# First batch chunk run as two 64-row halves, with re-spread embedding gathers and new unit modes for the early periods

A Trainium2 kernel in raw Bass, reviewed for correctness before it was run.

## The reference

~~~python
import numpy as np
import jax
import jax.numpy as jnp
def _softmax(x, axis=-1):
    return jax.nn.softmax(x, axis=axis)
def _gelu(x):
    return jax.nn.gelu(x, approximate=True)
def _silu(x):
    return jax.nn.silu(x)
def _sigmoid(x):
    return jax.nn.sigmoid(x)
def _layernorm(x, axis=-1, eps=1e-05):
    m = jnp.mean(x, axis=axis, keepdims=True)
    v = jnp.var(x, axis=axis, keepdims=True)
    return (x - m) / jnp.sqrt(v + eps)
def _scatter_add(tgt, idx, src, axis=0):
    return tgt.at[idx].add(src)
def _segment_sum(src, seg, n):
    return jax.ops.segment_sum(src, seg, n)
kernel_name = 'mk_dlrm_tower_d1_rec_r8_466c62'
def setup_inputs(seed: int=0):
    np.random.seed(seed)
    _w = jnp.asarray
    def _rec_inputs():
        import jax
        import jax.numpy as jnp
        _tk = jax.random.key(seed)
        dense_ctx = jax.random.normal(jax.random.fold_in(_tk, 190), (512, 16), jnp.float32)
        ids = jnp.stack([jax.random.randint(jax.random.fold_in(_tk, 200 + f), (512,), 0, v, jnp.int32) for f, v in enumerate([125000, 125000, 125000, 1000, 12500, 12500, 1250, 12500, 1250, 1000, 1000, 1000, 12500, 1250, 1250, 1250, 1000, 12500, 12500, 12500, 1250, 1250, 1250, 1250, 1000, 1250, 1250, 1000, 1000, 1250, 1250, 1250])], axis=1)
        tbl_0 = 0.05 * jax.random.normal(jax.random.fold_in(_tk, 500 + 0), (125000, 64), jnp.float32)
        tbl_1 = 0.05 * jax.random.normal(jax.random.fold_in(_tk, 500 + 1), (125000, 64), jnp.float32)
        tbl_2 = 0.05 * jax.random.normal(jax.random.fold_in(_tk, 500 + 2), (125000, 64), jnp.float32)
        tbl_3 = 0.05 * jax.random.normal(jax.random.fold_in(_tk, 500 + 3), (1000, 64), jnp.float32)
        tbl_4 = 0.05 * jax.random.normal(jax.random.fold_in(_tk, 500 + 4), (12500, 64), jnp.float32)
        tbl_5 = 0.05 * jax.random.normal(jax.random.fold_in(_tk, 500 + 5), (12500, 64), jnp.float32)
        tbl_6 = 0.05 * jax.random.normal(jax.random.fold_in(_tk, 500 + 6), (1250, 64), jnp.float32)
        tbl_7 = 0.05 * jax.random.normal(jax.random.fold_in(_tk, 500 + 7), (12500, 64), jnp.float32)
        tbl_8 = 0.05 * jax.random.normal(jax.random.fold_in(_tk, 500 + 8), (1250, 64), jnp.float32)
        tbl_9 = 0.05 * jax.random.normal(jax.random.fold_in(_tk, 500 + 9), (1000, 64), jnp.float32)
        tbl_10 = 0.05 * jax.random.normal(jax.random.fold_in(_tk, 500 + 10), (1000, 64), jnp.float32)
        tbl_11 = 0.05 * jax.random.normal(jax.random.fold_in(_tk, 500 + 11), (1000, 64), jnp.float32)
        tbl_12 = 0.05 * jax.random.normal(jax.random.fold_in(_tk, 500 + 12), (12500, 64), jnp.float32)
        tbl_13 = 0.05 * jax.random.normal(jax.random.fold_in(_tk, 500 + 13), (1250, 64), jnp.float32)
        tbl_14 = 0.05 * jax.random.normal(jax.random.fold_in(_tk, 500 + 14), (1250, 64), jnp.float32)
        tbl_15 = 0.05 * jax.random.normal(jax.random.fold_in(_tk, 500 + 15), (1250, 64), jnp.float32)
        tbl_16 = 0.05 * jax.random.normal(jax.random.fold_in(_tk, 500 + 16), (1000, 64), jnp.float32)
        tbl_17 = 0.05 * jax.random.normal(jax.random.fold_in(_tk, 500 + 17), (12500, 64), jnp.float32)
        tbl_18 = 0.05 * jax.random.normal(jax.random.fold_in(_tk, 500 + 18), (12500, 64), jnp.float32)
        tbl_19 = 0.05 * jax.random.normal(jax.random.fold_in(_tk, 500 + 19), (12500, 64), jnp.float32)
        tbl_20 = 0.05 * jax.random.normal(jax.random.fold_in(_tk, 500 + 20), (1250, 64), jnp.float32)
        tbl_21 = 0.05 * jax.random.normal(jax.random.fold_in(_tk, 500 + 21), (1250, 64), jnp.float32)
        tbl_22 = 0.05 * jax.random.normal(jax.random.fold_in(_tk, 500 + 22), (1250, 64), jnp.float32)
        tbl_23 = 0.05 * jax.random.normal(jax.random.fold_in(_tk, 500 + 23), (1250, 64), jnp.float32)
        tbl_24 = 0.05 * jax.random.normal(jax.random.fold_in(_tk, 500 + 24), (1000, 64), jnp.float32)
        tbl_25 = 0.05 * jax.random.normal(jax.random.fold_in(_tk, 500 + 25), (1250, 64), jnp.float32)
        tbl_26 = 0.05 * jax.random.normal(jax.random.fold_in(_tk, 500 + 26), (1250, 64), jnp.float32)
        tbl_27 = 0.05 * jax.random.normal(jax.random.fold_in(_tk, 500 + 27), (1000, 64), jnp.float32)
        tbl_28 = 0.05 * jax.random.normal(jax.random.fold_in(_tk, 500 + 28), (1000, 64), jnp.float32)
        tbl_29 = 0.05 * jax.random.normal(jax.random.fold_in(_tk, 500 + 29), (1250, 64), jnp.float32)
        tbl_30 = 0.05 * jax.random.normal(jax.random.fold_in(_tk, 500 + 30), (1250, 64), jnp.float32)
        tbl_31 = 0.05 * jax.random.normal(jax.random.fold_in(_tk, 500 + 31), (1250, 64), jnp.float32)
        _rk = jax.random.fold_in(_tk, 7)
        W_top1 = 0.0693375 * jax.random.normal(jax.random.fold_in(_tk, 801), (208, 512), jnp.float32)
        W_top2 = 0.0441942 * jax.random.normal(jax.random.fold_in(_tk, 802), (512, 256), jnp.float32)
        W_top3 = 0.0625 * jax.random.normal(jax.random.fold_in(_tk, 803), (256, 1), jnp.float32)
        b_top1 = jnp.zeros((512,), jnp.float32)
        b_top2 = jnp.zeros((256,), jnp.float32)
        return (dense_ctx, ids, tbl_0, tbl_1, tbl_2, tbl_3, tbl_4, tbl_5, tbl_6, tbl_7, tbl_8, tbl_9, tbl_10, tbl_11, tbl_12, tbl_13, tbl_14, tbl_15, tbl_16, tbl_17, tbl_18, tbl_19, tbl_20, tbl_21, tbl_22, tbl_23, tbl_24, tbl_25, tbl_26, tbl_27, tbl_28, tbl_29, tbl_30, tbl_31, W_top1, b_top1, W_top2, b_top2, W_top3)
    dense_ctx, ids, tbl_0, tbl_1, tbl_2, tbl_3, tbl_4, tbl_5, tbl_6, tbl_7, tbl_8, tbl_9, tbl_10, tbl_11, tbl_12, tbl_13, tbl_14, tbl_15, tbl_16, tbl_17, tbl_18, tbl_19, tbl_20, tbl_21, tbl_22, tbl_23, tbl_24, tbl_25, tbl_26, tbl_27, tbl_28, tbl_29, tbl_30, tbl_31, W_top1, b_top1, W_top2, b_top2, W_top3 = _rec_inputs()
    def _L0_rec_setup():
        import jax, jax.numpy as jnp
        import numpy as np
        FIELD = 32
        DIM = 64
        LAYER_SIZE = (128, 128)
        def _cin(x, weights, biases):
            B, F, D = x.shape
            hidden = x
            finals = []
            n_layers = len(weights)
            for i, (w, b) in enumerate(zip(weights, biases)):
                size = w.shape[0]
                z = jnp.einsum('bhd,bfd->bhfd', hidden, x).reshape(B, hidden.shape[1] * F, D)
                y = jnp.einsum('bcd,oc->bod', z, w) + b[None, :, None]
                y = jax.nn.relu(y)
                if i != n_layers - 1:
                    hidden, direct = (y[:, :size // 2, :], y[:, size // 2:, :])
                else:
                    direct = y
                finals.append(direct)
            return jnp.concatenate(finals, axis=1).sum(-1)
        key = jax.random.key(seed)
        ks = jax.random.split(key, 5)
        B = 512
        x = jax.random.normal(ks[0], (B, FIELD, DIM), dtype=jnp.float32)
        field_nums = [FIELD]
        params = {}
        for i, size in enumerate(LAYER_SIZE):
            in_ch = field_nums[-1] * field_nums[0]
            fan = 1.0 / np.sqrt(in_ch)
            params[f'w{i}'] = jax.random.uniform(ks[1 + 2 * i % 4], (size, in_ch), minval=-fan, maxval=fan, dtype=jnp.float32)
            params[f'b{i}'] = jax.random.uniform(ks[2 + 2 * i % 4], (size,), minval=-fan, maxval=fan, dtype=jnp.float32)
            field_nums.append(size // 2)
        return {'cin_inputs': x, 'w0': params['w0'], 'b0': params['b0'], 'w1': params['w1'], 'b1': params['b1']}
    _L0_rec_all = _L0_rec_setup()
    _L0_rec_in = {k: v for k, v in _L0_rec_all.items() if k in ('w0', 'b0', 'w1', 'b1')}
    del _L0_rec_all
    return {'dense_ctx': dense_ctx, 'ids': ids, 'tbl_0': tbl_0, 'tbl_1': tbl_1, 'tbl_2': tbl_2, 'tbl_3': tbl_3, 'tbl_4': tbl_4, 'tbl_5': tbl_5, 'tbl_6': tbl_6, 'tbl_7': tbl_7, 'tbl_8': tbl_8, 'tbl_9': tbl_9, 'tbl_10': tbl_10, 'tbl_11': tbl_11, 'tbl_12': tbl_12, 'tbl_13': tbl_13, 'tbl_14': tbl_14, 'tbl_15': tbl_15, 'tbl_16': tbl_16, 'tbl_17': tbl_17, 'tbl_18': tbl_18, 'tbl_19': tbl_19, 'tbl_20': tbl_20, 'tbl_21': tbl_21, 'tbl_22': tbl_22, 'tbl_23': tbl_23, 'tbl_24': tbl_24, 'tbl_25': tbl_25, 'tbl_26': tbl_26, 'tbl_27': tbl_27, 'tbl_28': tbl_28, 'tbl_29': tbl_29, 'tbl_30': tbl_30, 'tbl_31': tbl_31, 'W_top1': W_top1, 'b_top1': b_top1, 'W_top2': W_top2, 'b_top2': b_top2, 'W_top3': W_top3, 'L0_rec_w0': _L0_rec_in['w0'], 'L0_rec_b0': _L0_rec_in['b0'], 'L0_rec_w1': _L0_rec_in['w1'], 'L0_rec_b1': _L0_rec_in['b1']}
def reference(dense_ctx, ids, tbl_0, tbl_1, tbl_2, tbl_3, tbl_4, tbl_5, tbl_6, tbl_7, tbl_8, tbl_9, tbl_10, tbl_11, tbl_12, tbl_13, tbl_14, tbl_15, tbl_16, tbl_17, tbl_18, tbl_19, tbl_20, tbl_21, tbl_22, tbl_23, tbl_24, tbl_25, tbl_26, tbl_27, tbl_28, tbl_29, tbl_30, tbl_31, W_top1, b_top1, W_top2, b_top2, W_top3, L0_rec_w0, L0_rec_b0, L0_rec_w1, L0_rec_b1):
    import jax
    import jax.numpy as jnp
    def _L0_rec_ref(cin_inputs, w0, b0, w1, b1):
        import jax, jax.numpy as jnp
        import numpy as np
        FIELD = 32
        DIM = 64
        LAYER_SIZE = (128, 128)
        def _cin(x, weights, biases):
            B, F, D = x.shape
            hidden = x
            finals = []
            n_layers = len(weights)
            for i, (w, b) in enumerate(zip(weights, biases)):
                size = w.shape[0]
                z = jnp.einsum('bhd,bfd->bhfd', hidden, x).reshape(B, hidden.shape[1] * F, D)
                y = jnp.einsum('bcd,oc->bod', z, w) + b[None, :, None]
                y = jax.nn.relu(y)
                if i != n_layers - 1:
                    hidden, direct = (y[:, :size // 2, :], y[:, size // 2:, :])
                else:
                    direct = y
                finals.append(direct)
            return jnp.concatenate(finals, axis=1).sum(-1)
        return _cin(cin_inputs, [w0, w1], [b0, b1])
    e = jnp.stack([tbl_0[ids[:, 0]], tbl_1[ids[:, 1]], tbl_2[ids[:, 2]], tbl_3[ids[:, 3]], tbl_4[ids[:, 4]], tbl_5[ids[:, 5]], tbl_6[ids[:, 6]], tbl_7[ids[:, 7]], tbl_8[ids[:, 8]], tbl_9[ids[:, 9]], tbl_10[ids[:, 10]], tbl_11[ids[:, 11]], tbl_12[ids[:, 12]], tbl_13[ids[:, 13]], tbl_14[ids[:, 14]], tbl_15[ids[:, 15]], tbl_16[ids[:, 16]], tbl_17[ids[:, 17]], tbl_18[ids[:, 18]], tbl_19[ids[:, 19]], tbl_20[ids[:, 20]], tbl_21[ids[:, 21]], tbl_22[ids[:, 22]], tbl_23[ids[:, 23]], tbl_24[ids[:, 24]], tbl_25[ids[:, 25]], tbl_26[ids[:, 26]], tbl_27[ids[:, 27]], tbl_28[ids[:, 28]], tbl_29[ids[:, 29]], tbl_30[ids[:, 30]], tbl_31[ids[:, 31]]], axis=1)
    z = _L0_rec_ref(e, L0_rec_w0, L0_rec_b0, L0_rec_w1, L0_rec_b1)
    z = z.reshape(z.shape[0], -1)
    h = jnp.concatenate([z, dense_ctx], axis=1)
    h = jnp.maximum(h @ W_top1 + b_top1, 0.0)
    h = jnp.maximum(h @ W_top2 + b_top2, 0.0)
    y = h @ W_top3
    return y
_drawn_inputs = setup_inputs
def setup_inputs(seed=0):
    import zlib
    import numpy as np
    out = dict(_drawn_inputs(seed))
    spreads = {'b_top1': (0.0, 0.418), 'b_top2': (0.0, 0.1)}
    factors = {'tbl_0': 8.0,
     'tbl_1': 8.0,
     'tbl_2': 8.0,
     'tbl_3': 8.0,
     'tbl_4': 8.0,
     'tbl_5': 8.0,
     'tbl_6': 8.0,
     'tbl_7': 8.0,
     'tbl_8': 8.0,
     'tbl_9': 8.0,
     'tbl_10': 8.0,
     'tbl_11': 8.0,
     'tbl_12': 8.0,
     'tbl_13': 8.0,
     'tbl_14': 8.0,
     'tbl_15': 8.0,
     'tbl_16': 8.0,
     'tbl_17': 8.0,
     'tbl_18': 8.0,
     'tbl_19': 8.0,
     'tbl_20': 8.0,
     'tbl_21': 8.0,
     'tbl_22': 8.0,
     'tbl_23': 8.0,
     'tbl_24': 8.0,
     'tbl_25': 8.0,
     'tbl_26': 8.0,
     'tbl_27': 8.0,
     'tbl_28': 8.0,
     'tbl_29': 8.0,
     'tbl_30': 8.0,
     'tbl_31': 8.0,
     'L0_rec_w1': 6.603}
    for name, (base, spread) in spreads.items():
        noise = np.random.default_rng([zlib.crc32(name.encode()), seed]).standard_normal(out[name].shape)
        drawn = base * np.exp(spread * noise) if base else spread * noise
        out[name] = jnp.asarray(drawn.astype(out[name].dtype))
    for name, factor in factors.items():
        out[name] = (out[name] * factor).astype(out[name].dtype)
    return out
~~~

## The kernel before

This version passed the check below.

~~~python
from contextlib import ExitStack
import concourse.bass as bass
from concourse import mybir
import numpy as np
F32 = mybir.dt.float32
F32R = mybir.dt.float32r
I32 = mybir.dt.int32
ALU = mybir.AluOpType
ACT = mybir.ActivationFunctionType
AX_X = mybir.AxisListType.X
P = 128
B, F, D = 512, 32, 64
H = 64
NC = B // P
ND = 4
N = ND * P
G = NC * D // ND
GC = D // ND
T = 4
LAST = G - 1
REPEATS = 5
LAYER_2 = "ACBD"
HALF = dict(A=0, C=0, B=1, D=1)
SWAP = dict(A=0, C=1, B=0, D=1)
ZF, ZS = 5, 3
def mode(unit):
    name, g = unit
    if name in "PD":
        return "F"
    if g == LAST and name != "A":
        return "F" if name == "B" else "V"
    if name == "A" and g < 11 and g % 2:
        return "F"
    if name == "C" and g < 11:
        return "P" if g % 2 else "V"
    if name == "C" and g < 43:
        return "V" if g % 3 == 0 else "P"
    return "P"
LATER_GATHERS = [(c, f) for c in range(1, NC) for f in range(F)]
def gathers(g):
    first = min(3 * g, 33) + 2 * max(0, g - 11)
    return LATER_GATHERS[first:first + (3 if g < 11 else 2)]
def period(g):
    if g < 0:
        return [("P", 0)]
    return [u for u in [("A", g), ("P", g + 1), ("C", g), ("B", g), ("D", g)] if u[1] < G]
UNITS = [u for g in range(-1, G) for u in period(g)]
WHOLE = [u for u in UNITS if mode(u) == "F"]
SPLIT = [u for u in UNITS if mode(u) != "F"]
LOW = {m: [u for u in SPLIT if mode(u) == m] for m in "PV"}
NTH = {u: i + 1 for i, u in enumerate(UNITS)}
NTH_WHOLE = {u: i + 1 for i, u in enumerate(WHOLE)}
NTH_SPLIT = {u: i + 1 for i, u in enumerate(SPLIT)}
NTH_LOW = {u: i + 1 for m in "PV" for i, u in enumerate(LOW[m])}
WHOLE_NAMES = "PABD"
SPLIT_NAMES = "ACB"
def slot(u):
    return (NTH[u] - 1) % ZF
def split_slot(u):
    return (NTH_SPLIT[u] - 1) % ZS
def closing(g):
    if mode(("B", g)) != "F":
        return ("B", g)
    return ("C", g) if mode(("C", g)) != "F" else ("D", g)
def view(t, offset, dims):
    whole = t[:]
    return bass.AP(tensor=whole.tensor, offset=offset, ap=[list(whole.ap[0])] + [list(d) for d in dims])
def dlrm_tower(nc, dense_ctx, ids, tables, W_top1, b_top1, W_top2, b_top2, W_top3, w0, b0, w1, b1,
               eye, out):
    with ExitStack() as ctx:
        def sb(name, shape, dt=F32):
            return ctx.enter_context(nc.sbuf_tensor(name, shape, dt))
        def ps(name, shape):
            return ctx.enter_context(nc.psum_tensor(name, shape, F32))
        def sem(name):
            return ctx.enter_context(nc.semaphore(name))
        emb = sb("emb", [P, F, NC, D])
        idx = sb("idx", [P, NC, F], I32)
        wh = sb("wh", [P, len(SPLIT_NAMES), T, P], F32R)
        wl = sb("wl", [P, len(SPLIT_NAMES), T, P], F32R)
        wf = sb("wf", [P, len(WHOLE_NAMES), T, P])
        wSf = sb("wSf", [P, P])
        wS = sb("wS", [P, P], F32R)
        ident = sb("ident", [P, P])
        bias0 = sb("bias0", [P, 1])
        bias1 = sb("bias1", [P, 1])
        xs = sb("xs", [P, 3 * T + 2, N])
        stage = sb("stage", [P, F, ND])
        xf = sb("xf", [P, P])
        zf = sb("zf", [P, ZF, T, N])
        zh = sb("zh", [P, ZS, T, N], F32R)
        zl = sb("zl", [P, ZS, T, N], F32R)
        zS = sb("zS", [P, N], F32R)
        acc1 = sb("acc1", [P, 2, N])
        acc2 = sb("acc2", [P, 2, N])
        zsum = sb("zsum", [P, 2, B])
        wt1a = sb("wt1a", [P, B])
        wt1b = sb("wt1b", [P, B])
        wt1c = sb("wt1c", [16, B])
        wt2 = sb("wt2", [P, 4, 256])
        wt3 = sb("wt3", [P, 2])
        bt1 = sb("bt1", [P, 4])
        bt2 = sb("bt2", [P, 2])
        dense = sb("dense", [P, NC, 16])
        denseT = sb("denseT", [16, B])
        xd = [xs[:, 0:T], xs[:, T:2 * T]]
        xe = xs[:, 2 * T:3 * T]
        x0 = xs[:, 3 * T]
        xt = xs[:, 3 * T + 1]
        xs_flat = xs[:].rearrange("p t n -> p (t n)")
        w0_twice = xs_flat[:, 0:2048]
        w0_ext = xs_flat[:, 2048:4096]
        w1_nat = xs_flat[:, 4096:6144]
        zf_flat = zf[:].rearrange("p a t n -> p (a t n)")
        w1_ext = zf_flat[:, 0:4096]
        sym = zf_flat[:, 4096:4096 + 512]
        sym16 = zf_flat[:, 4608:4608 + 128]
        w1_rot = zf_flat[:, 5120:5120 + 2048]
        emb_flat = emb[:].rearrange("p f c d -> p (f c d)")
        act1 = emb_flat[:, 1024:3072].rearrange("p (m n) -> p m n", m=4)
        act2 = emb_flat[:, 3072:4096].rearrange("p (m n) -> p m n", m=2)
        yrow = emb_flat[0:1, 4096:4608]
        py1 = ps("py1", [P, N])
        py2 = ps("py2", [P, 2, N])
        hid = ps("hid", [P, 2, N])
        px0 = ps("px0", [P, N])
        pt = ps("pt", [P, N])
        pzS = ps("pzS", [P, N])
        banks = [py1[:], py2[:, 0], py2[:, 1], hid[:, 0], hid[:, 1]]
        top1 = [hid[:, 0], hid[:, 1], px0[:], pt[:]]
        top2 = [pzS[:], py1[:]]
        x_dram = nc.dram_tensor("x_dram", [G, REPEATS * F, N], F32, kind="Internal")
        ids_in, consts_in, cin_in, top_in = sem("ids_in"), sem("consts_in"), sem("cin_in"), sem("top_in")
        gathered = [sem("gathered%d" % c) for c in range(NC)]
        w_doubled, w_turned = sem("w_doubled"), sem("w_turned")
        w_high, w_low, s_low, dense_turned = sem("w_high"), sem("w_low"), sem("s_low"), sem("dense_turned")
        staged, turned, xf_ready, x_stored = sem("staged"), sem("turned"), sem("xf_ready"), sem("x_stored")
        x0_in, xt_in, xe_in = sem("x0_in"), sem("xt_in"), sem("xe_in")
        xd_in = [sem("xd_in0"), sem("xd_in1")]
        x0_ready = sem("x0_ready")
        mult, hi, used_whole, used_split = sem("mult"), sem("hi"), sem("used_whole"), sem("used_split")
        lo = dict(V=sem("lo_v"), P=sem("lo_p"))
        s_mult, s_hi, s_lo = sem("s_mult"), sem("s_hi"), sem("s_lo")
        y1_ready, straight, swapped = sem("y1_ready"), sem("straight"), sem("swapped")
        dir1_ready, dir2_ready = sem("dir1_ready"), sem("dir2_ready")
        acc1_done, acc2_done = sem("acc1_done"), sem("acc2_done")
        zsum_ready = sem("zsum_ready")
        top_mm, top_act = sem("top_mm"), sem("top_act")
        y_ready, y_out = sem("y_ready"), sem("y_out")
        def need_low(eng, u):
            eng.wait_ge(lo[mode(u)], NTH_LOW[u])
        def need_used(eng, u):
            if mode(u) == "F":
                eng.wait_ge(used_whole, NTH_WHOLE[u])
            else:
                eng.wait_ge(used_split, NTH_SPLIT[u])
        block = ctx.enter_context(nc.Block())
        @block.sync
        def _(sp):
            sp.dma_start(idx[:], ids.rearrange("(c p) f -> p c f", p=P)).then_inc(ids_in, 16)
            sp.dma_start(ident[:], eye).then_inc(consts_in, 16)
            sp.dma_start(w0_twice[:, 0:1024], w0).then_inc(cin_in, 16)
            sp.dma_start(w0_twice[:, 1024:2048], w0).then_inc(cin_in, 16)
            sp.dma_start(w1_nat, w1).then_inc(cin_in, 16)
            sp.dma_start(bias0[:], b0.rearrange("(p a) -> p a", a=1)).then_inc(consts_in, 16)
            sp.dma_start(bias1[:], b1.rearrange("(p a) -> p a", a=1)).then_inc(consts_in, 16)
            sp.dma_start(wt1a[H:P, :], W_top1[0:H, :]).then_inc(top_in, 16)
            sp.dma_start(wt1b[:], W_top1[H:H + P, :]).then_inc(top_in, 16)
            sp.dma_start(wt1c[:], W_top1[H + P:H + P + 16, :]).then_inc(top_in, 16)
            sp.dma_start(wt2[:], W_top2.rearrange("(k p) n -> p k n", p=P)).then_inc(top_in, 16)
            sp.dma_start(wt3[:], W_top3.rearrange("(k p) n -> p (k n)", p=P), allow_slow_non_contiguous=True).then_inc(top_in, 16)
            sp.dma_start(bt1[:], b_top1.rearrange("(k p) -> p k", p=P), allow_slow_non_contiguous=True).then_inc(top_in, 16)
            sp.dma_start(bt2[:], b_top2.rearrange("(k p) -> p k", p=P), allow_slow_non_contiguous=True).then_inc(top_in, 16)
            sp.dma_start(dense[:], dense_ctx.rearrange("(c p) n -> p c n", p=P)).then_inc(top_in, 16)
            def store_x(k):
                sp.wait_ge(xf_ready, k + 1)
                dst = x_dram[k, 0:1, :]
                sp.dma_start(bass.AP(tensor=dst.tensor, offset=dst.offset, ap=[[N, F], [P, ND], [F * N, REPEATS], [1, P]]),
                             view(xf, 0, [[0, REPEATS], [1, P]])).then_inc(x_stored, 16)
            def run_of_rows(k, r):
                src = x_dram[k, r:r + 1, :]
                return bass.AP(tensor=src.tensor, offset=src.offset, ap=[[N, P], [1, N]])
            def block_rows(k, j, t):
                src = x_dram[k, 4 * t + j:4 * t + j + 1, :]
                return bass.AP(tensor=src.tensor, offset=src.offset, ap=[[N, F], [4 * N, T], [1, N]])
            def load_x0(k):
                sp.wait_ge(x_stored, 16 * (k + 1))
                if k >= 1:
                    sp.wait_ge(x0_ready, k)
                sp.dma_start(x0, run_of_rows(k, 0)).then_inc(x0_in, 16)
            def load_xt(k):
                if k >= 1:
                    sp.wait_ge(s_mult, k)
                sp.dma_start(xt, run_of_rows(k, 16)).then_inc(xt_in, 16)
            def load_xd(k):
                if k >= 2:
                    sp.wait_ge(mult, NTH["C", k - 2])
                for j in (0, 2, 1, 3):
                    sp.dma_start(xd[k % 2][F * j:F * j + F], block_rows(k, j, 0)).then_inc(xd_in[k % 2], 16)
            def load_xe(k):
                if k >= 1:
                    sp.wait_ge(mult, NTH["D", k - 1])
                for j in (0, 2, 1, 3):
                    sp.dma_start(xe[F * j:F * j + F], block_rows(k, j, T)).then_inc(xe_in, 16)
            sp.wait_ge(w_turned, 6)
            store_x(0)
            load_x0(0)
            load_xd(0)
            load_xt(0)
            store_x(1)
            load_x0(1)
            load_xe(0)
            load_xt(1)
            load_xd(1)
            store_x(2)
            for g in range(G):
                if g + 2 < G:
                    load_x0(g + 2)
                    load_xt(g + 2)
                    load_xd(g + 2)
                if g + 3 < G:
                    store_x(g + 3)
                if g + 1 < G:
                    load_xe(g + 1)
            sp.wait_ge(y_ready, 1)
            sp.dma_start(out.rearrange("b a -> a b"), yrow).then_inc(y_out, 16)
            sp.wait_ge(y_out, 16)
        @block.gpsimd
        def _(pool):
            pool.wait_ge(ids_in, 16)
            def gather(c, f):
                pool.indirect_dma_start(
                    out=emb[:, f, c, :], out_offset=None, in_=tables[f],
                    in_offset=bass.IndirectOffsetOnAxis(ap=idx[:, c, f:f + 1], axis=0),
                ).then_inc(gathered[c], 16)
            def low(u):
                if mode(u) != "P":
                    return
                s, q = slot(u), split_slot(u)
                pool.wait_ge(hi, NTH_SPLIT[u])
                pool.tensor_tensor(zl[:, q], zf[:, s], zh[:, q].bitcast(F32), ALU.subtract).then_inc(lo["P"], 1)
            for f in range(F):
                gather(0, f)
            for g in range(G):
                now = gathers(g)
                low(("A", g))
                for c, f in now[0:1]:
                    gather(c, f)
                low(("C", g))
                for c, f in now[1:2]:
                    gather(c, f)
                low(("B", g))
                for c, f in now[2:3]:
                    gather(c, f)
        @block.scalar
        def _(act):
            for b, name in enumerate("PACBD"):
                act.wait_ge(w_turned, b + 1)
                if name in WHOLE_NAMES:
                    act.activation(wf[:, WHOLE_NAMES.index(name)].rearrange("p t n -> p (t n)"), banks[b], ACT.Copy).then_inc(w_high, 1)
                if name in SPLIT_NAMES:
                    act.activation(wh[:, SPLIT_NAMES.index(name)].rearrange("p t n -> p (t n)"), banks[b], ACT.Copy).then_inc(w_high, 1)
            act.wait_ge(w_turned, 6)
            act.activation(wS[:], pt[:, 0:P], ACT.Copy).then_inc(w_high, 1)
            act.activation(wSf[:], pt[:, 0:P], ACT.Copy).then_inc(w_high, 1)
            act.wait_ge(consts_in, 48)
            def stage_x(k):
                if k >= 1:
                    act.wait_ge(turned, k)
                if k % GC == 0:
                    act.wait_ge(gathered[k // GC], 16 * F)
                cols = emb[:].rearrange("p f c d -> p f (c d)")[:, :, ND * k:ND * k + ND]
                act.activation(stage[:], cols, ACT.Copy).then_inc(staged, 1)
            def copy_xf(k):
                act.wait_ge(turned, k + 1)
                if k >= 1:
                    act.wait_ge(x_stored, 16 * k)
                act.activation(xf[:], pt[:, 0:P], ACT.Copy).then_inc(xf_ready, 1)
            def copy_x0(k):
                act.wait_ge(x0_in, 16 * (k + 1))
                if k == 0:
                    act.wait_ge(s_low, 3)
                else:
                    act.wait_ge(s_mult, k)
                act.activation(px0[:], x0, ACT.Copy).then_inc(x0_ready, 1)
            def high(u):
                if mode(u) == "F":
                    return
                s, q, i = slot(u), split_slot(u), NTH_SPLIT[u]
                act.wait_ge(mult, NTH[u])
                if i > ZS:
                    act.wait_ge(used_split, i - ZS)
                act.activation(zh[:, q], zf[:, s], ACT.Copy).then_inc(hi, 1)
            def high_s(k):
                act.wait_ge(s_mult, k + 1)
                if k >= 1:
                    act.wait_ge(y1_ready, k)
                act.activation(zS[:], pzS[:], ACT.Copy).then_inc(s_hi, 1)
            def finish_straight(k):
                act.wait_ge(y1_ready, k + 1)
                if k >= 1:
                    act.wait_ge(mult, NTH["B", k - 1])
                else:
                    act.wait_ge(w_low, 3)
                act.activation(hid[0:H, 0], py1[0:H], ACT.Relu, bias=bias0[0:H]).then_inc(straight, 1)
                act.activation(hid[H:P, 0], py1[0:H], ACT.Relu, bias=bias0[0:H]).then_inc(straight, 1)
            def finish_dir1(k):
                act.activation(py1[H:P], py1[H:P], ACT.Relu, bias=bias0[H:P]).then_inc(dir1_ready, 1)
            def finish_swapped(k):
                if k >= 1:
                    act.wait_ge(mult, NTH["D", k - 1])
                act.activation(hid[0:F, 1], py1[F:H], ACT.Relu, bias=bias0[F:H]).then_inc(swapped, 1)
                act.activation(hid[F:H, 1], py1[0:F], ACT.Relu, bias=bias0[0:F]).then_inc(swapped, 1)
                act.wait_ge(swapped, 3 * k + 2)
                act.activation(hid[H:P, 1], hid[0:H, 1], ACT.Copy).then_inc(swapped, 1)
            def finish_2(g):
                need_used(act, closing(g))
                act.activation(py2[:, g % 2], py2[:, g % 2], ACT.Relu, bias=bias1[:]).then_inc(dir2_ready, 1)
            stage_x(0)
            copy_xf(0)
            stage_x(1)
            copy_x0(0)
            copy_xf(1)
            stage_x(2)
            high_s(0)
            copy_x0(1)
            copy_xf(2)
            finish_straight(0)
            finish_dir1(0)
            finish_swapped(0)
            for g in range(G):
                high(("A", g))
                if g + 1 < G:
                    high_s(g + 1)
                    if g + 2 < G:
                        copy_x0(g + 2)
                if g + 3 < G:
                    stage_x(g + 3)
                if g >= 1:
                    finish_2(g - 1)
                high(("C", g))
                if g + 3 < G:
                    copy_xf(g + 3)
                high(("B", g))
                if g + 1 < G:
                    finish_straight(g + 1)
                    finish_dir1(g + 1)
                    finish_swapped(g + 1)
            finish_2(LAST)
            for m in range(4):
                act.wait_ge(top_mm, m + 1)
                act.activation(act1[:, m], top1[m], ACT.Relu, bias=bt1[:, m:m + 1]).then_inc(top_act, 1)
            for m in range(2):
                act.wait_ge(top_mm, 4 + m + 1)
                act.activation(act2[:, m], top2[m], ACT.Relu, bias=bt2[:, m:m + 1]).then_inc(top_act, 1)
            act.wait_ge(top_mm, 7)
            act.activation(yrow, py2[0:1, 0], ACT.Copy).then_inc(y_ready, 1)
        @block.vector
        def _(dve):
            dve.wait_ge(cin_in, 48)
            dve.tensor_copy(w0_ext.rearrange("p (h a f) -> p h a f", a=2, f=F),
                            w0_twice[:, 0:1024].rearrange("p (h a f) -> p h a f", a=1, f=F)
                            .to_broadcast([P, F, 2, F])).then_inc(w_doubled, 1)
            dve.tensor_copy(w1_ext.rearrange("p (h a f) -> p h a f", a=2, f=F),
                            w1_nat.rearrange("p (h a f) -> p h a f", a=1, f=F)
                            .to_broadcast([P, H, 2, F])).then_inc(w_doubled, 1)
            dve.wait_ge(w_doubled, 2)
            straight_w = view(xs, 2048, [[1, 16], [2 * F + 1, F]])
            crossed_w = view(xs, 0, [[F, 16], [F + 1, F]])
            dve.tensor_tensor(sym.rearrange("p (r i) -> p r i", i=F), straight_w, crossed_w, ALU.add).then_inc(w_doubled, 1)
            dve.wait_ge(w_doubled, 3)
            dve.tensor_copy(sym[:, 0:F], view(xs, 2048, [[2 * F + 1, F]])).then_inc(w_doubled, 1)
            dve.tensor_copy(sym16.rearrange("p (j i) -> p j i", i=F),
                            view(xs, 2048 + 16, [[0, 4], [2 * F + 1, F]])).then_inc(w_doubled, 1)
            for half in range(2):
                for swap in range(2):
                    for u in range(2):
                        group = w1_rot[:, 512 * (2 * half + swap):512 * (2 * half + swap) + 512]
                        dve.tensor_copy(group.rearrange("p (s u i) -> p s u i", u=2, i=F)[:, :, u],
                                        view(zf, F * (u ^ swap) * 2 * F + 16 * half + u, [[2, 8], [2 * F + 1, F]])
                                        ).then_inc(w_doubled, 1)
            done = 0
            for b, name in enumerate("PACBD"):
                done += (name in WHOLE_NAMES) + (name in SPLIT_NAMES)
                if name in SPLIT_NAMES:
                    q = SPLIT_NAMES.index(name)
                    dve.wait_ge(w_high, done)
                    dve.tensor_tensor(wl[:, q].rearrange("p t n -> p (t n)"), banks[b],
                                      wh[:, q].rearrange("p t n -> p (t n)").bitcast(F32), ALU.subtract).then_inc(w_low, 1)
            dve.wait_ge(w_high, done + 2)
            dve.tensor_tensor(wS[32:64], wSf[32:64], wS[32:64].bitcast(F32), ALU.subtract).then_inc(s_low, 1)
            dve.tensor_tensor(wS[96:128], wSf[96:128], wS[96:128].bitcast(F32), ALU.subtract).then_inc(s_low, 1)
            dve.wait_ge(dense_turned, 1)
            dve.tensor_copy(denseT[:], px0[0:16]).then_inc(s_low, 1)
            dve.wait_ge(w_turned, 6)
            def products(u):
                name, g = u
                if NTH[u] > ZF:
                    prev = UNITS[NTH[u] - 1 - ZF]
                    if mode(prev) == "F":
                        need_used(dve, prev)
                    else:
                        need_low(dve, prev)
                if name == "P":
                    dve.wait_ge(xd_in[g % 2], 16 * T * (g // 2 + 1))
                    dve.wait_ge(x0_ready, g + 1)
                    left, right = xd[g % 2], view(px0, 0, [[0, T], [1, N]])
                else:
                    if name == "A":
                        dve.wait_ge(straight, 2 * (g + 1))
                    if name == "C":
                        dve.wait_ge(swapped, 3 * (g + 1))
                    if name == "B":
                        dve.wait_ge(xe_in, 16 * T * (g + 1))
                    left, right = (xe if HALF[name] else xd[g % 2]), view(hid, N * SWAP[name], [[0, T], [1, N]])
                dve.tensor_tensor(zf[:, slot(u)], left, right, ALU.mult).then_inc(mult, 1)
            def products_s(k):
                dve.wait_ge(xt_in, 16 * (k + 1))
                if k >= 1:
                    dve.wait_ge(s_lo, k)
                dve.tensor_tensor(pzS[:], xt, px0[:], ALU.mult).then_inc(s_mult, 1)
            def low_s(k):
                dve.wait_ge(s_hi, k + 1)
                dve.tensor_tensor(zS[H:P], pzS[H:P], zS[H:P].bitcast(F32), ALU.subtract).then_inc(s_lo, 1)
            def low(u):
                if mode(u) != "V":
                    return
                s, q = slot(u), split_slot(u)
                dve.wait_ge(hi, NTH_SPLIT[u])
                dve.tensor_tensor(zl[:, q], zf[:, s], zh[:, q].bitcast(F32), ALU.subtract).then_inc(lo["V"], 1)
            def add_1(k):
                dve.wait_ge(dir1_ready, k + 1)
                if k >= 1:
                    dve.wait_ge(acc1_done, k)
                s = acc1[H:P, k // GC % 2]
                if k % GC == 0:
                    if k // GC >= 2:
                        dve.wait_ge(zsum_ready, 2 * (k // GC - 2) + 1)
                    dve.tensor_copy(s, py1[H:P]).then_inc(acc1_done, 1)
                else:
                    dve.tensor_tensor(s, py1[H:P], s, ALU.add).then_inc(acc1_done, 1)
            def add_2(g):
                dve.wait_ge(dir2_ready, g + 1)
                if g >= 1:
                    dve.wait_ge(acc2_done, g)
                s = acc2[:, g // GC % 2]
                if g % GC == 0:
                    if g // GC >= 2:
                        dve.wait_ge(zsum_ready, 2 * (g // GC - 2) + 2)
                    dve.tensor_copy(s, py2[:, g % 2]).then_inc(acc2_done, 1)
                else:
                    dve.tensor_tensor(s, py2[:, g % 2], s, ALU.add).then_inc(acc2_done, 1)
            def sum_d(a, c):
                acc, rows = ((acc1, slice(H, P)), (acc2, slice(0, P)))[a]
                dve.wait_ge((acc1_done, acc2_done)[a], (c + 1) * GC)
                dve.tensor_reduce(zsum[rows, a, P * c:P * c + P], acc[rows, c % 2].rearrange("p (d b) -> p b d", d=ND),
                                  AX_X, ALU.add).then_inc(zsum_ready, 1)
            products(("P", 0))
            products_s(0)
            low_s(0)
            for g in range(G):
                products(("A", g))
                add_1(g)
                if g + 1 < G:
                    products(("P", g + 1))
                    products_s(g + 1)
                products(("C", g))
                if g + 1 < G:
                    low_s(g + 1)
                if g >= 1:
                    add_2(g - 1)
                products(("B", g))
                low(("C", g))
                products(("D", g))
                if g % GC == 1 and g > GC:
                    sum_d(0, g // GC - 1)
                if g % GC == 2 and g > GC:
                    sum_d(1, g // GC - 1)
            sum_d(0, NC - 1)
            add_2(LAST)
            sum_d(1, NC - 1)
        @block.tensor
        def _(pe):
            pe.wait_ge(consts_in, 48)
            pe.wait_ge(w_doubled, 5 + 8)
            for t in range(T * 5):
                src = sym[:, P * t:P * t + P] if t < T else w1_rot[:, P * (t - T):P * (t - T) + P]
                tr = pe.transpose(banks[t // T][:, P * (t % T):P * (t % T) + P], src, ident[:])
                if t % T == T - 1:
                    tr.then_inc(w_turned, 1)
            pe.transpose(pt[:, 0:P], sym16, ident[:]).then_inc(w_turned, 1)
            pe.wait_ge(top_in, 16 * 8)
            for c in range(NC):
                tr = pe.transpose(px0[0:16, P * c:P * c + P], dense[:, c, :], ident[:])
            tr.then_inc(dense_turned, 1)
            def turn_x(k):
                pe.wait_ge(staged, k + 1)
                if k >= 1:
                    pe.wait_ge(xf_ready, k)
                pe.transpose(pt[:, 0:P], stage[:].rearrange("p f d -> p (f d)"), ident[:]).then_inc(turned, 1)
            def bank(u):
                return py1[:] if u[0] == "P" else py2[:, u[1] % 2]
            def main(u):
                name, g = u
                s, y, first = slot(u), bank(u), name in "PA"
                if name == "P" and g >= 1:
                    pe.wait_ge(swapped, 3 * g)
                    pe.wait_ge(acc1_done, g)
                if name == "A" and g >= 2:
                    pe.wait_ge(acc2_done, g - 1)
                if mode(u) == "F":
                    ends = name != "P" and closing(g) == u
                    w = WHOLE_NAMES.index(name)
                    pe.wait_ge(mult, NTH[u])
                    for h in range(T):
                        mm = pe.matmul(y, wf[:, w, h], zf[:, s, h], start=first and h == 0, stop=ends and h == T - 1)
                    mm.then_inc(used_whole, 1)
                else:
                    q, w = split_slot(u), SPLIT_NAMES.index(name)
                    pe.wait_ge(hi, NTH_SPLIT[u])
                    for h in range(T):
                        pe.matmul(y, wh[:, w, h], zh[:, q, h], start=first and h == 0, stop=False)
                        pe.matmul(y, wl[:, w, h], zh[:, q, h], start=False, stop=False)
            def late(u):
                name, g = u
                if mode(u) == "F":
                    return
                q, w, y, ends = split_slot(u), SPLIT_NAMES.index(name), bank(u), closing(g) == u
                need_low(pe, u)
                for h in range(T):
                    mm = pe.matmul(y, wh[:, w, h], zl[:, q, h], start=False, stop=ends and h == T - 1)
                mm.then_inc(used_split, 1)
            def tail(k):
                pe.wait_ge(s_lo, k + 1)
                pe.matmul(py1[:], wS[:], zS[:], start=False, stop=True).then_inc(y1_ready, 1)
            def top_1_begin(m):
                cols = slice(P * m, P * m + P)
                pe.matmul(top1[m], wt1c[:, cols], denseT[:], start=True, stop=False)
                pe.matmul(top1[m], wt1a[H:P, cols], zsum[H:P, 0], start=False, stop=False)
            def top_1_end(m):
                pe.matmul(top1[m], wt1b[:, P * m:P * m + P], zsum[:, 1], start=False, stop=True).then_inc(top_mm, 1)
            pe.wait_ge(s_low, 3)
            pe.wait_ge(w_low, 3)
            turn_x(0)
            turn_x(1)
            turn_x(2)
            main(("P", 0))
            tail(0)
            for g in range(G):
                main(("A", g))
                if g >= 1:
                    late(("B", g - 1))
                if g + 1 < G:
                    main(("P", g + 1))
                    tail(g + 1)
                if g + 3 < G:
                    turn_x(g + 3)
                late(("A", g))
                main(("C", g))
                main(("B", g))
                main(("D", g))
                late(("C", g))
            late(("B", LAST))
            pe.wait_ge(xf_ready, G)
            pe.wait_ge(mult, len(UNITS))
            pe.wait_ge(zsum_ready, 2 * NC - 1)
            for m in range(4):
                top_1_begin(m)
            pe.wait_ge(zsum_ready, 2 * NC)
            for m in range(4):
                top_1_end(m)
            for m in range(2):
                for k in range(4):
                    if m == 0:
                        pe.wait_ge(top_act, k + 1)
                    mm = pe.matmul(top2[m], wt2[:, k, P * m:P * m + P], act1[:, k], start=k == 0, stop=k == 3)
                mm.then_inc(top_mm, 1)
            for k in range(2):
                pe.wait_ge(top_act, 4 + k + 1)
                mm = pe.matmul(py2[0:1, 0], wt3[:, k:k + 1], act2[:, k], start=k == 0, stop=k == 1)
            mm.then_inc(top_mm, 1)
_SMALL = ["W_top1", "b_top1", "W_top2", "b_top2", "W_top3", "L0_rec_w0", "L0_rec_b0", "L0_rec_w1", "L0_rec_b1"]
_INS = ["dense_ctx", "ids"] + ["tbl_%d" % f for f in range(F)] + _SMALL
def kernel(**inputs):
    import concourse.bacc as _bacc
    from concourse.bass_utils import run_bass_kernel_spmd as _run
    nc = _bacc.Bacc("TRN2", target_bir_lowering=False, num_devices=1)
    arrays, args = {}, {}
    given = {name: np.ascontiguousarray(inputs[name]) for name in _INS}
    given["eye"] = np.eye(P, dtype=np.float32)
    for name, a in given.items():
        arrays["in_" + name] = a
        args[name] = nc.dram_tensor("in_" + name, a.shape, mybir.dt.from_np(a.dtype), kind="ExternalInput").ap()
    out = nc.dram_tensor("out_0", (B, 1), F32, kind="ExternalOutput").ap()
    dlrm_tower(nc, args["dense_ctx"], args["ids"], [args["tbl_%d" % f] for f in range(F)],
               *[args[name] for name in _SMALL], args["eye"], out)
    r = _run(nc, [arrays], core_ids=[0])
    return r.results[0]["out_0"]
~~~

## The change

The change lets the interaction layers start after gathering only the first 64 batch rows, not the first 128. Chunk 0 becomes two runs of eight groups, each holding 64 rows by eight dims in the same 512 columns. The second half's gathers join the background stream of later gathers, at seven, then four, then two per period. Before period 13, all A units use the whole fp32 path, and C residuals go to GpSimd. Accumulators, reductions and final waits are re-indexed by run rather than by chunk.

~~~diff
--- before.py
+++ after.py
@@ -28,19 +28,27 @@
     if name in "PD":
         return "F"
     if g == LAST and name != "A":
         return "F" if name == "B" else "V"
-    if name == "A" and g < 11 and g % 2:
+    if name == "A" and g < 13:
         return "F"
-    if name == "C" and g < 11:
-        return "P" if g % 2 else "V"
+    if name == "C" and g < 13:
+        return "P"
     if name == "C" and g < 43:
         return "V" if g % 3 == 0 else "P"
     return "P"
-LATER_GATHERS = [(c, f) for c in range(1, NC) for f in range(F)]
+HB = P // 2
+HALVED = GC
+RUN_ENDS = [GC // 2, GC] + [GC * (c + 1) for c in range(1, NC)]
+def run(g):
+    return next(r for r, e in enumerate(RUN_ENDS) if g < e)
+def first_of_run(g):
+    return g == 0 or g in RUN_ENDS
+LATER_GATHERS = [(c, f) for c in range(NC) for f in range(F)]
+PER_PERIOD = [7] * 5 + [4] * 8 + [2] * (G - 13)
 def gathers(g):
-    first = min(3 * g, 33) + 2 * max(0, g - 11)
-    return LATER_GATHERS[first:first + (3 if g < 11 else 2)]
+    first = sum(PER_PERIOD[:g])
+    return LATER_GATHERS[first:first + PER_PERIOD[g]]
 def period(g):
     if g < 0:
         return [("P", 0)]
     return [u for u in [("A", g), ("P", g + 1), ("C", g), ("B", g), ("D", g)] if u[1] < G]
@@ -75,8 +83,9 @@
         def sem(name):
             return ctx.enter_context(nc.semaphore(name))
         emb = sb("emb", [P, F, NC, D])
         idx = sb("idx", [P, NC, F], I32)
+        idx_half = sb("idx_half", [HB, F], I32)
         wh = sb("wh", [P, len(SPLIT_NAMES), T, P], F32R)
         wl = sb("wl", [P, len(SPLIT_NAMES), T, P], F32R)
         wf = sb("wf", [P, len(WHOLE_NAMES), T, P])
         wSf = sb("wSf", [P, P])
@@ -84,9 +93,9 @@
         ident = sb("ident", [P, P])
         bias0 = sb("bias0", [P, 1])
         bias1 = sb("bias1", [P, 1])
         xs = sb("xs", [P, 3 * T + 2, N])
-        stage = sb("stage", [P, F, ND])
+        stage = sb("stage", [P, 2, F, ND])
         xf = sb("xf", [P, P])
         zf = sb("zf", [P, ZF, T, N])
         zh = sb("zh", [P, ZS, T, N], F32R)
         zl = sb("zl", [P, ZS, T, N], F32R)
@@ -157,8 +166,9 @@
         block = ctx.enter_context(nc.Block())
         @block.sync
         def _(sp):
             sp.dma_start(idx[:], ids.rearrange("(c p) f -> p c f", p=P)).then_inc(ids_in, 16)
+            sp.dma_start(idx_half[:], ids[HB:P, :]).then_inc(ids_in, 16)
             sp.dma_start(ident[:], eye).then_inc(consts_in, 16)
             sp.dma_start(w0_twice[:, 0:1024], w0).then_inc(cin_in, 16)
             sp.dma_start(w0_twice[:, 1024:2048], w0).then_inc(cin_in, 16)
             sp.dma_start(w1_nat, w1).then_inc(cin_in, 16)
@@ -226,10 +236,18 @@
             sp.dma_start(out.rearrange("b a -> a b"), yrow).then_inc(y_out, 16)
             sp.wait_ge(y_out, 16)
         @block.gpsimd
         def _(pool):
-            pool.wait_ge(ids_in, 16)
+            pool.wait_ge(ids_in, 32)
+            def gather_half(f, rows, index):
+                pool.indirect_dma_start(
+                    out=emb[rows, f, 0, :], out_offset=None, in_=tables[f],
+                    in_offset=bass.IndirectOffsetOnAxis(ap=index, axis=0),
+                ).then_inc(gathered[0], 16)
             def gather(c, f):
+                if c == 0:
+                    gather_half(f, slice(HB, P), idx_half[:, f:f + 1])
+                    return
                 pool.indirect_dma_start(
                     out=emb[:, f, c, :], out_offset=None, in_=tables[f],
                     in_offset=bass.IndirectOffsetOnAxis(ap=idx[:, c, f:f + 1], axis=0),
                 ).then_inc(gathered[c], 16)
@@ -239,19 +257,20 @@
                 s, q = slot(u), split_slot(u)
                 pool.wait_ge(hi, NTH_SPLIT[u])
                 pool.tensor_tensor(zl[:, q], zf[:, s], zh[:, q].bitcast(F32), ALU.subtract).then_inc(lo["P"], 1)
             for f in range(F):
-                gather(0, f)
+                gather_half(f, slice(0, HB), idx[0:HB, 0, f:f + 1])
             for g in range(G):
                 now = gathers(g)
                 low(("A", g))
-                for c, f in now[0:1]:
+                third = (len(now) + 2) // 3
+                for c, f in now[0:third]:
                     gather(c, f)
                 low(("C", g))
-                for c, f in now[1:2]:
+                for c, f in now[third:2 * third]:
                     gather(c, f)
                 low(("B", g))
-                for c, f in now[2:3]:
+                for c, f in now[2 * third:]:
                     gather(c, f)
         @block.scalar
         def _(act):
             for b, name in enumerate("PACBD"):
@@ -266,12 +285,20 @@
             act.wait_ge(consts_in, 48)
             def stage_x(k):
                 if k >= 1:
                     act.wait_ge(turned, k)
-                if k % GC == 0:
-                    act.wait_ge(gathered[k // GC], 16 * F)
-                cols = emb[:].rearrange("p f c d -> p f (c d)")[:, :, ND * k:ND * k + ND]
-                act.activation(stage[:], cols, ACT.Copy).then_inc(staged, 1)
+                if k < HALVED:
+                    h, d = k // (GC // 2), 2 * ND * (k % (GC // 2))
+                    if first_of_run(k):
+                        act.wait_ge(gathered[0], 16 * F * (h + 1))
+                    rows = slice(HB * h, HB * h + HB)
+                    cols = emb[rows, :, 0, d:d + 2 * ND].rearrange("p f (a d) -> p a f d", a=2)
+                    act.activation(stage[rows], cols, ACT.Copy).then_inc(staged, 1)
+                else:
+                    if first_of_run(k):
+                        act.wait_ge(gathered[k // GC], 16 * F)
+                    cols = emb[:].rearrange("p f c d -> p f (c d)")[:, :, ND * k:ND * k + ND]
+                    act.activation(stage[:, 0], cols, ACT.Copy).then_inc(staged, 1)
             def copy_xf(k):
                 act.wait_ge(turned, k + 1)
                 if k >= 1:
                     act.wait_ge(x_stored, 16 * k)
@@ -431,30 +458,31 @@
             def add_1(k):
                 dve.wait_ge(dir1_ready, k + 1)
                 if k >= 1:
                     dve.wait_ge(acc1_done, k)
-                s = acc1[H:P, k // GC % 2]
-                if k % GC == 0:
-                    if k // GC >= 2:
-                        dve.wait_ge(zsum_ready, 2 * (k // GC - 2) + 1)
+                s = acc1[H:P, run(k) % 2]
+                if first_of_run(k):
+                    if run(k) >= 2:
+                        dve.wait_ge(zsum_ready, 2 * (run(k) - 2) + 1)
                     dve.tensor_copy(s, py1[H:P]).then_inc(acc1_done, 1)
                 else:
                     dve.tensor_tensor(s, py1[H:P], s, ALU.add).then_inc(acc1_done, 1)
             def add_2(g):
                 dve.wait_ge(dir2_ready, g + 1)
                 if g >= 1:
                     dve.wait_ge(acc2_done, g)
-                s = acc2[:, g // GC % 2]
-                if g % GC == 0:
-                    if g // GC >= 2:
-                        dve.wait_ge(zsum_ready, 2 * (g // GC - 2) + 2)
+                s = acc2[:, run(g) % 2]
+                if first_of_run(g):
+                    if run(g) >= 2:
+                        dve.wait_ge(zsum_ready, 2 * (run(g) - 2) + 2)
                     dve.tensor_copy(s, py2[:, g % 2]).then_inc(acc2_done, 1)
                 else:
                     dve.tensor_tensor(s, py2[:, g % 2], s, ALU.add).then_inc(acc2_done, 1)
-            def sum_d(a, c):
+            def sum_d(a, r):
                 acc, rows = ((acc1, slice(H, P)), (acc2, slice(0, P)))[a]
-                dve.wait_ge((acc1_done, acc2_done)[a], (c + 1) * GC)
-                dve.tensor_reduce(zsum[rows, a, P * c:P * c + P], acc[rows, c % 2].rearrange("p (d b) -> p b d", d=ND),
+                dve.wait_ge((acc1_done, acc2_done)[a], RUN_ENDS[r])
+                b, b0 = (HB, HB * r) if RUN_ENDS[r] <= HALVED else (P, P * (r - 1))
+                dve.tensor_reduce(zsum[rows, a, b0:b0 + b], acc[rows, r % 2].rearrange("p (d b) -> p b d", b=b),
                                   AX_X, ALU.add).then_inc(zsum_ready, 1)
             products(("P", 0))
             products_s(0)
             low_s(0)
@@ -471,15 +499,15 @@
                     add_2(g - 1)
                 products(("B", g))
                 low(("C", g))
                 products(("D", g))
-                if g % GC == 1 and g > GC:
-                    sum_d(0, g // GC - 1)
-                if g % GC == 2 and g > GC:
-                    sum_d(1, g // GC - 1)
-            sum_d(0, NC - 1)
+                if g - 1 in RUN_ENDS:
+                    sum_d(0, run(g) - 1)
+                if g - 2 in RUN_ENDS:
+                    sum_d(1, run(g) - 1)
+            sum_d(0, len(RUN_ENDS) - 1)
             add_2(LAST)
-            sum_d(1, NC - 1)
+            sum_d(1, len(RUN_ENDS) - 1)
         @block.tensor
         def _(pe):
             pe.wait_ge(consts_in, 48)
             pe.wait_ge(w_doubled, 5 + 8)
@@ -496,9 +524,15 @@
             def turn_x(k):
                 pe.wait_ge(staged, k + 1)
                 if k >= 1:
                     pe.wait_ge(xf_ready, k)
-                pe.transpose(pt[:, 0:P], stage[:].rearrange("p f d -> p (f d)"), ident[:]).then_inc(turned, 1)
+                if k < HALVED:
+                    rows = slice(HB * (k // (GC // 2)), HB * (k // (GC // 2)) + HB)
+                    for a in range(2):
+                        tr = pe.transpose(pt[:, HB * a:HB * a + HB], stage[rows, a].rearrange("p f d -> p (f d)"), ident[rows, rows])
+                    tr.then_inc(turned, 1)
+                else:
+                    pe.transpose(pt[:, 0:P], stage[:, 0].rearrange("p f d -> p (f d)"), ident[:]).then_inc(turned, 1)
             def bank(u):
                 return py1[:] if u[0] == "P" else py2[:, u[1] % 2]
             def main(u):
                 name, g = u
@@ -562,12 +596,12 @@
                 late(("C", g))
             late(("B", LAST))
             pe.wait_ge(xf_ready, G)
             pe.wait_ge(mult, len(UNITS))
-            pe.wait_ge(zsum_ready, 2 * NC - 1)
+            pe.wait_ge(zsum_ready, 2 * len(RUN_ENDS) - 1)
             for m in range(4):
                 top_1_begin(m)
-            pe.wait_ge(zsum_ready, 2 * NC)
+            pe.wait_ge(zsum_ready, 2 * len(RUN_ENDS))
             for m in range(4):
                 top_1_end(m)
             for m in range(2):
                 for k in range(4):
~~~

## The check

The check is the build for the chip, then a run in the instruction-level simulator with its race detector on. The run must end, and the outputs must be finite and agree with the reference within bounds. The ways it can end:

A. it passes
B. a data race: two accesses to the same memory (SBUF, PSUM or DRAM) that nothing orders, a PSUM bank conflict among them
C. a semaphore race: a wait that different increments can meet, or an increment or clear that is not ordered with a wait and can change what the wait sees
D. deadlock or hang: instructions wait on each other for ever, whether the build finds the cycle, the simulator stops, or the run times out
E. NaN or inf turns up in an output or on the way
F. wrong values: finite, but they differ from the reference by more than the check allows
G. a read of memory that was never written or still holds another tile's data, or an access out of bounds
H. the build refuses the kernel: no space, an operand or instruction that the hardware rules do not allow, or a check of the builder such as low-precision accumulation
I. the chip stops the program with an error

## The review, before the run

**Column layout: safe.** For k < 16, `stage[rows]` is [64, 2, 32, 4], and `cols` has the same shape after `"p f (a d) -> p a f d"`. The offset `2 * ND * (k % 8)` runs from 0 to 56, so all 64 dims are covered. The two transposes write `pt` columns 0–63 and 64–127. After `store_x`, a column is (d, a, b) with b innermost at 64. `sum_d` with `b=HB` therefore sums eight dims per row, and dim order does not matter to a sum.

**Operands: safe.** Each transpose has K=64 starting at partition 0 or 64, with `ident[rows, rows]` on the same partitions. `wt1a[H:P]` already uses that row position. `turned` is raised by the second transpose, and PE completes in order. `stage` reuse waits on `turned`, and `pt` reuse on `xf_ready`.

**Runs: safe.** `RUN_ENDS` is [8, 16, 32, 48, 64]. The in-loop `sum_d` calls fall at g = 9/10, 17/18, 33/34 and 49/50, with the last pair after the loop. That makes ten increments against PE waits of 9 and 10. Run 2 reuses accumulator 0 at k=16 after `zsum_ready` ≥ 1 (≥ 2 for acc2), and both were raised by g=10. The `zsum` columns start at 0, 64, 128, 256 and 384.

**Modes: safe.** `used_whole` still follows P, A, P, D order and `used_split` follows C, B order in the early periods. A's slot is freed by `need_used`. ZS=3 with two split units per period gives no cycle: `high(B,1)` is the fourth split unit and needs only `late(C,0)`.

**Gather supply: safe.** 35 gathers are issued by the end of g=4, and `stage_x(8)` at g=5 needs 32. 67 are issued by g=12 (64 needed), 99 by g=28 (96 needed), and all 128 by g=44. No deadlock found.

**Space: safe.** The listed tensors total about 204.8 KB per partition against roughly 213 KB usable.

**`emb` regions: disjoint.** The first half reads partitions 0–63 while the second half's gathers write 64–127.

**Least trusted: the `gathered[0]` semaphore.** Both halves increment it through `.then_inc(gathered[0], 16)`. `stage_x(0)` waits `act.wait_ge(gathered[0], 16 * F * (h + 1))`, which is 512 for h=0. That identifies the first 32 gathers only if no second-half gather can complete before the first half's whole count has arrived.

In the Pool stream the 32 first-half gathers are followed by `low(("A", 0))`. A at g=0 is now mode "F", so `low` returns without waiting. `now` has seven entries and `third` is 3. Three second-half gathers are therefore issued straight away.

The first Pool instruction after them that depends on ScalarE is `low(("C", 0))`, which waits on `hi`. So 35 DMAs, worth 560 increments, can be in flight against a wait for 512. Increments from gathers 33–35 can stand in for missing ones from 1–32.

The Trainium skill's DMA page says two DMAs in flight must not share a semaphore this way. Each DMA's count is built from engines that finish independently, and a later one's early completions can fill an earlier one's count. The read of `emb[0:64]` would then be unordered with a gather.

The previous version had one semaphore per chunk, each waited on for its full total. `xd_in` is likewise split in two because two loads are in flight. The old mode "P" for (A, 0) would also have held these gathers behind `hi`. The new mode table removed that hold. The h=1 wait for 1024 is sound because it equals the total.

The remaining doubt is whether the detector treats gathers from one Pool queue as completing in order. Nothing in the earlier code relies on that.

**Numerics:** more units use full fp32, so error should shrink.

Chances: A 0.20, B 0.07, C 0.64, D 0.02, E 0.01, F 0.02, G 0.01, H 0.03, I 0.00.

Forecast: C

## The result

The version failed with a semaphore race.

~~~text
SemaphoreRace: Activation (I-1991) waits for semaphore $104 gathered0 >= 512, which can be met by Pool (I-1160) (incremented it to 16), Pool (I-1163) (incremented it to 32), Pool (I-1166) (incremented it to 48), Pool (I-1169) (incremented it to 64), Pool (I-1172) (incremented it to 80), Pool (I-1175) (incremented it to 96), Pool (I-1178) (incremented it to 112), Pool (I-1181) (incremented it to 128), Pool (I-1184) (incremented it to 144), Pool (I-1187) (incremented it to 160), Pool (I-1190) (incremented it to 176), Pool (I-1193) (incremented it to 192), Pool (I-1196) (incremented it to 208), Pool (I-1199) (incremented it to 224), Pool (I-1202) (incremented it to 240), Pool (I-1205) (incremented it to 256), Pool (I-1208) (incremented it to 272), Pool (I-1211) (incremented it to 288), Pool (I-1214) (incremented it to 304), Pool (I-1217) (incremented it to 320), Pool (I-1220) (incremented it to 336), Pool (I-1223) (incremented it to 352), Pool (I-1226) (incremented it to 368), Pool (I-1229) (incremented it to 384), Pool (I-1232) (incremented it to 400), Pool (I-1235) (incremented it to 416), Pool (I-1238) (incremented it to 432), Pool (I-1241) (incremented it to 448), Pool (I-1244) (incremented it to 464), Pool (I-1247) (incremented it to 480), Pool (I-1250) (incremented it to 496), [cut]
~~~

## The repair

A later version passed the same check. Against the failing version:

~~~diff
--- before.py
+++ after.py
@@ -140,7 +140,7 @@
         top2 = [pzS[:], py1[:]]
         x_dram = nc.dram_tensor("x_dram", [G, REPEATS * F, N], F32, kind="Internal")
         ids_in, consts_in, cin_in, top_in = sem("ids_in"), sem("consts_in"), sem("cin_in"), sem("top_in")
-        gathered = [sem("gathered%d" % c) for c in range(NC)]
+        gathered, half_gathered = [sem("gathered%d" % c) for c in range(NC)], sem("half_gathered")
         w_doubled, w_turned = sem("w_doubled"), sem("w_turned")
         w_high, w_low, s_low, dense_turned = sem("w_high"), sem("w_low"), sem("s_low"), sem("dense_turned")
         staged, turned, xf_ready, x_stored = sem("staged"), sem("turned"), sem("xf_ready"), sem("x_stored")
@@ -238,14 +238,14 @@
         @block.gpsimd
         def _(pool):
             pool.wait_ge(ids_in, 32)
-            def gather_half(f, rows, index):
+            def gather_half(f, h, index):
                 pool.indirect_dma_start(
-                    out=emb[rows, f, 0, :], out_offset=None, in_=tables[f],
+                    out=emb[HB * h:HB * h + HB, f, 0, :], out_offset=None, in_=tables[f],
                     in_offset=bass.IndirectOffsetOnAxis(ap=index, axis=0),
-                ).then_inc(gathered[0], 16)
+                ).then_inc(half_gathered if h else gathered[0], 16)
             def gather(c, f):
                 if c == 0:
-                    gather_half(f, slice(HB, P), idx_half[:, f:f + 1])
+                    gather_half(f, 1, idx_half[:, f:f + 1])
                     return
                 pool.indirect_dma_start(
                     out=emb[:, f, c, :], out_offset=None, in_=tables[f],
@@ -258,7 +258,7 @@
                 pool.wait_ge(hi, NTH_SPLIT[u])
                 pool.tensor_tensor(zl[:, q], zf[:, s], zh[:, q].bitcast(F32), ALU.subtract).then_inc(lo["P"], 1)
             for f in range(F):
-                gather_half(f, slice(0, HB), idx[0:HB, 0, f:f + 1])
+                gather_half(f, 0, idx[0:HB, 0, f:f + 1])
             for g in range(G):
                 now = gathers(g)
                 low(("A", g))
@@ -289,7 +289,7 @@
                 if k < HALVED:
                     h, d = k // (GC // 2), 2 * ND * (k % (GC // 2))
                     if first_of_run(k):
-                        act.wait_ge(gathered[0], 16 * F * (h + 1))
+                        act.wait_ge(half_gathered if h else gathered[0], 16 * F)
                     rows = slice(HB * h, HB * h + HB)
                     cols = emb[rows, :, 0, d:d + 2 * ND].rearrange("p f (a d) -> p a f d", a=2)
                     act.activation(stage[rows], cols, ACT.Copy).then_inc(staged, 1)
~~~

## Which parts matter

Each of these was run through the same check:

- only the part of the repair at lines 143 to 143 (from `gathered = [sem("gathered%d" % c) for c in range(NC)]`) of the failing version: failed with a semaphore race, as before
- only the part of the repair at lines 261 to 261 (from `gather_half(f, slice(0, HB), idx[0:HB, 0, f:f + 1])`) of the failing version: was refused by the build ("  line 629, in kernel: dlrm_tower(nc, args["dense_ctx"], args["ids"], [args["tbl_%d" % f] for f in range(F)], /   line 238, in dlrm_tower: @block.gpsimd /   line 261, in _: gather_half(f, 0, idx[0:HB, 0, f:f + 1])")
- the repair without its part at lines 241 to 248 (from `def gather_half(f, rows, index):`) of the failing version: was refused by the build ("  line 629, in kernel: dlrm_tower(nc, args["dense_ctx"], args["ids"], [args["tbl_%d" % f] for f in range(F)], /   line 238, in dlrm_tower: @block.gpsimd /   line 261, in _: gather_half(f, 0, idx[0:HB, 0, f:f + 1])")
- the repair without its part at lines 292 to 292 (from `act.wait_ge(gathered[0], 16 * F * (h + 1))`) of the failing version: deadlocked ("DeadlockException: Deadlock detected! / simulate(): machine quiescent with 8 timeline(s) still parked — deadlock: /   core 0 I-1386: parked on SemWait { wait: SyncWait { sync_type: semaphore, id: 126, ant_name: Some("hi"), wait_mode: sem_ge_imm, wait_value: Some(11), wait_reg: None }, receive_overhead_ns: 35 }")

## Why

**The fault.** Both halves of chunk 0 raise one semaphore. `gather_half` ends in `.then_inc(gathered[0], 16)` whichever rows it fills. `stage_x` tells the halves apart by value alone: `act.wait_ge(gathered[0], 16 * F * (h + 1))`. With F = 32 that is 512 for h = 0 and 1024 for h = 1.

The value 1024 equals all 64 increments of 16, so that wait is exact. The value 512 means "first half landed" only if no second-half gather can count before the wait is met.

**Why one can.** The Pool stream issues 32 first-half gathers, then enters g = 0. `low(("A", 0))` returns at once, because `if name == "A" and g < 13:` makes that unit "F". `PER_PERIOD[0]` is 7, so `third` is (7 + 2) // 3 = 3. Three second-half gathers follow with no wait.

The next Pool wait is in `low(("C", 0))`, on `hi` ≥ 1. ScalarE raises that only after `stage_x(0)`. So exactly 35 gathers, worth 560, can be outstanding against a wait for 512. Up to 48 counts from the first half can be missing when the wait passes.

The tool names this wait: `gathered0 >= 512`. The printed list steps by 16 up to 496, which is 31 increments, and is then cut. The second-half gathers are therefore not visible in it.

**What removes it.** The repair adds `half_gathered` (line 143), sends second-half increments to it (`.then_inc(half_gathered if h else gathered[0], 16)`, lines 241 to 248), and waits on it (`act.wait_ge(half_gathered if h else gathered[0], 16 * F)`, line 292). Each semaphore then receives 32 × 16 = 512 and is waited on for 512. A full total cannot be met early, so this is a cure and not a silenced check. The gathers still issue in the same order and as early as before.

**What the runs of parts show.**
- Line 143 alone fails as before: a semaphore that nothing raises changes nothing.
- Line 261 alone, and the repair without lines 241 to 248, are refused by the build at line 261. There the call passes `0` to a function that still expects a slice. Line 261 only follows the new signature and has no bearing on the race.
- Without line 292 the kernel deadlocks. In ScalarE's loop body `stage_x(g + 3)` stands before `high(("C", g))`. At g = 5 `stage_x(8)` waits for 1024 on `gathered[0]`, which now stops at 512. Five periods of C and B have raised `hi` to 10, and the eleventh split unit is (C, 5), issued after `stage_x(8)`. The printed waiter, `hi` at `wait_value: Some(11)`, waits for ScalarE, and ScalarE waits for increments that nobody makes. ScalarE's own parked line is not in the excerpt; that step comes from the code.

By the code, lines 241 to 248 and 292 are both needed, and they need the name from line 143; the refused builds fail on the signature alone and do not test the race. The repair without line 143 or without line 261 was not run.

**Not settled.** A different cure might be to hold the second-half gathers behind a Pool wait on something that `stage_x(0)` raises. It was not run. Nothing shows whether the simulated values ever went wrong.

## On a chip

It could do harm. The Trainium skill's page "DMA: Bandwidth & Descriptors" says that a DMA's 16 engines finish independently, and that early completions of a later DMA on the same semaphore can fill an earlier one's count; it reports stale data seen that way on trn2. Here ScalarE could then copy rows of `emb` that a first-half gather has not yet written, though no chip run of this kernel is shown.

## The review in hindsight

The review was right. The deciding step was to walk the Pool stream past the 32 first-half gathers and ask what stops the next one. It found that `low` returns for (A, 0) under the new mode table and that `third` is 3. The first wait on ScalarE is then in `low(("C", 0))`, which gives "35 DMAs, worth 560 increments" against a wait for 512.

It also separated the sound wait from the unsound one: 1024 is the semaphore's full total, and 512 is not. The later repair makes every gather wait a full total.

Its stated doubt was whether the detector takes gathers of one Pool queue as completing in order. The runs answer that: giving the second half its own semaphore, with Pool's issue order unchanged, was what made the check pass. No flaw in the argument for the race; the space total is about 2 KB too high (the listed tensors come to about 202.7 KB), which changes nothing.

## What to carry to other kernels

When a batch of DMAs is split in two, check whether both parts still raise one semaphore. A wait for less than the full total identifies the first part only if something keeps the second part from counting until the first part's whole count has arrived. Otherwise give each part its own semaphore and wait for its whole count, changing the increment and the wait together: here, moving the increment without the wait deadlocked. When a mode table or schedule changes, recheck which waits it removes from the issuing engine's stream.
